# A change to a kernel

A Trainium2 kernel in raw Bass. Each change is traced through the code before it is run; then its result is given, and at the end why.

## The inputs

From the reference program:

~~~python
kernel_name = 'mk_macaron_d1_jaxref_r4_d4a4eb'
~~~

The reference program's inputs, by name, type and shape:

~~~text
L0_attn_x: float32 [2, 2048, 256]
L0_attn_norm_w: float32 [256]
L0_attn_W_in: float32 [1024, 256]
L0_attn_conv_w: float32 [512, 1, 4]
L0_attn_conv_b: float32 [512]
L0_attn_W_dt: float32 [512, 512]
L0_attn_b_dt: float32 [512]
L0_attn_W_B: float32 [16, 512]
L0_attn_W_C: float32 [16, 512]
L0_attn_A_log: float32 [512, 16]
L0_attn_D_param: float32 [512]
L0_attn_W_out: float32 [256, 512]
L0_attn_residual_scale: float32 []
L0_ffn_w1: float32 [1024, 256]
L0_ffn_b1: float32 [1024]
L0_ffn_w2: float32 [256, 1024]
L0_ffn_b2: float32 [256]
~~~

## The kernel

This version passes the check below. Parts that the changes do not touch are left out, as marked.

~~~python
import math
from collections import namedtuple
from contextlib import ExitStack
import concourse.bass as bass
from concourse import mybir
F32 = mybir.dt.float32
F32R = mybir.dt.float32r
ALU = mybir.AluOpType
ACT = mybir.ActivationFunctionType
AX = mybir.AxisListType
P = 128
B, L, D = 2, 2048, 256
E = 512
N = 16
H = 1024
TAPS = 4
KD, KE, KH = D // P, E // P, H // P
TT = 256
TILES = L // TT
G = B * TT // P
COLS = B * TT
S = 10
W = S + 1
ROWS = KE * B * N
CB = 12
CT = CB * S
BLOCKS = -(-L // S)
# ... lines 28 to 30 left out
A_HALF = 5.0
DTA_HALF = 8.0
SHARP = 0.5
# ... lines 34 to 40 stand in the diff
    own, first, second = areas
    RING, GF, XT = 4, 4, 3
    LAST = TILES - 1
    psT, psR, psD = banks[:, 0:2], banks[:, 2:6], banks[:, 6:8]
    psN = psT.rearrange("p k (h d) -> p (k h) d", d=D)
# ... lines 46 to 65 left out
    bcs = second.put("bcs", [2 * N, COLS])
# ... lines 67 to 81 left out
        sem(n) for n in ("raw1_in", "raw2_in", "w1n_in", "w2n_in", "b_in", "p_in", "padded"))
    filled, consts, set_up, pad_zero, halo_done = (
        sem(n) for n in ("filled", "consts", "set_up", "pad_zero", "halo_done"))
    signs, sums, means = (sem(n) for n in ("signs", "sums", "means"))
    xn_ready, t1_done, hi_ready, lo_ready = (sem(n) for n in ("xn_ready", "t1_done", "hi_ready", "lo_ready"))
    ring_done, ring_read = sem("ring_done"), sem("ring_read")
# ... lines 88 to 92 left out
    th_ready, dt_ready, u_ready = sem("th_ready"), sem("dt_ready"), sem("u_ready")
    r_out, sg_out, bc_out, dt_out, u_out = (sem(n) for n in ("r_out", "sg_out", "bc_out", "dt_out", "u_out"))
    x_in = [sem(f"x_in{q}") for q in range(XT)]
    xc_out = [sem(f"xc_out{q}") for q in range(2)]
    order = [("up", i, m) for i in range(2) for m in range(KH)]
    for i in range(TILES):
# ... lines 99 to 109 stand in the diff
        return bass.ds(i * TT, TT)
    def store(sp, name, tile, done, i):
        sp.dma_start(dram[name][:, :, steps(i)],
                     tile.rearrange("p a (b t) -> p (a b) t", b=B)).then_inc(done, 16)
    def store_dt_u(sp, i):
        sp.wait_ge(dt_ready, i + 1)
# ... lines 116 to 121 stand in the diff
            dve.wait_ge(dt_out, 16 * i)
        dve.tensor_scalar(dt[:], v[:], DT_HALF / SHARP, DT_MID, ALU.mult, ALU.add).then_inc(dt_ready, 1)
        dve.wait_ge(dt_ready, i + 1)
        if i >= 1:
            dve.wait_ge(u_out, 16 * i)
        dve.tensor_tensor(u[:], dt[:], xc[:, i % 2], ALU.mult).then_inc(u_ready, 1)
    def sync(sp, scan, post):
# ... lines 129 to 142 left out
            sp.dma_start(dram["bc"][:, :, steps(i)],
                         bcs[:].rearrange("p (b t) -> p b t", b=B)).then_inc(bc_out, 16)
# ... lines 145 to 152 left out
        for dst, src in ((win[:], dram["winT"].rearrange("(k p) m -> p k m", p=P)),
                         (convw[:], dram["convw"]), (convb[:], dram["convb"]),
                         (normw[:], dram["normw"]), (bdt[:], dram["bdt"]),
                         (wdt[:], dram["wdtT"].rearrange("(k p) m -> p k m", p=P)),
                         (wbc[:], dram["wbcT"].rearrange("(k p) m -> p k m", p=P))):
# ... lines 158 to 162 left out
        sp.dma_start(dram["dt"][:, :, L:LP], zero).then_inc(padded, 16)
        sp.dma_start(dram["u"][:, :, L:LP], zero).then_inc(padded, 16)
        sp.dma_start(dram["bc"][:, :, L:LP], zero[0:2 * N, 0:B, :]).then_inc(padded, 16)
        for b in range(B):
            sp.dma_start(dram["ub"][b, L:L + S].rearrange("t v x -> (t v) x"),
                         pad[0:S * SPLITS].rearrange("p a c -> p (a c)")[:, 0:ROW]).then_inc(padded, 16)
        store_r(0)
        for i in range(TILES):
            if i + XT < TILES:
                load_x(i + XT, 0, 1)
            if i >= 1:
                store_bc(i - 1)
# ... lines 175 to 180 stand in the diff
            store(sp, "sg", sg[:], sg_out, i)
            if i >= 1:
                store_dt_u(sp, i - 1)
            if i == 4:
                scan.load_piece(sp, 0)
            if i < LAST:
# ... lines 187 to 192 stand in the diff
                scan.load_first(sp)
        store_bc(LAST)
    def gpsimd(pool, scan):
        pool.memset(w.ident[:], 0.0).then_inc(filled, 1)
        pool.memset(w.mhalf[:], -0.5).then_inc(filled, 1)
        pool.wait_ge(filled, 2)
        pool.affine_select(out=w.ident[:], in_=w.ident[:], compare_op=ALU.not_equal, fill=1.0,
# ... lines 200 to 205 left out
        def norm2(i):
# ... lines 207 to 218 left out
            pool.tensor_tensor(s2[:], ln2.mv[:, :, 0], ln2.rs[:], ALU.mult).then_inc(ln2_steps, 1)
            pool.wait_ge(ln2_steps, 2 * i + 2)
            for k in range(G):
                pool.tensor_scalar(r[:, k, :], x1[:, k, :], s1[:, k:k + 1], s2[:, k:k + 1],
                                   ALU.mult, ALU.subtract).then_inc(r_ready, 1)
        rstd1(0)
        rstd1(1)
        norm2(0)
        for i in range(TILES):
            if i + 2 < TILES:
# ... lines 229 to 236 stand in the diff
            if n >= RING:
                pe.wait_ge(ring_read, n - RING + 1)
            return psR[:, n % RING, :]
        def turn_xn(i):
            pe.wait_ge(xn_ready, G * (i + 1))
            for k in range(KD):
                for q in range(G):
                    mm = pe.transpose(psT[:, k, q * P:(q + 1) * P], xn[:, q, k * P:(k + 1) * P], w.ident[:])
                mm.then_inc(t1_done, 1)
        def up(i):
            pe.wait_ge(hi_ready, KD * (i + 1))
            pe.wait_ge(lo_ready, KD * (i + 1))
            for m in range(KH):
                out = fill(("up", i, m))
                for k in range(KD):
                    for half in range(2):
                        mm = pe.matmul(out, w.s1[:, k, m * P:(m + 1) * P], xT[:, half, k, :],
                                       start=(k == 0 and half == 0), stop=(k == KD - 1 and half == 1))
                mm.then_inc(ring_done, 1)
        def down(i):
# ... lines 257 to 260 left out
            for d in range(KD):
                for k in range(KH):
                    if d == 0:
                        pe.wait_ge(split_lo, KH * i + k + 1)
                    for half in range(2):
                        mm = pe.matmul(psD[:, d, :], w.s2[:, k, d * P:(d + 1) * P], g[:, half, k, :],
                                       start=(k == 0 and half == 0), stop=(k == KH - 1 and half == 1))
                mm.then_inc(dn_done, 1)
        def turn_y(i):
# ... lines 270 to 272 left out
            for q in range(G):
                for d in range(KD):
                    mm = pe.transpose(psN[:, q, d * P:(d + 1) * P], yT[:, d, q * P:(q + 1) * P], w.ident[:])
            mm.then_inc(t2_done, 1)
        def turn_zn(i):
            pe.wait_ge(zn_ready, G * (i + 1))
            pe.wait_ge(x1_ready, i + 1)
            for k in range(KD):
                for q in range(G):
                    mm = pe.transpose(psT[:, k, q * P:(q + 1) * P], zn[:, q, k * P:(k + 1) * P], w.ident[:])
                mm.then_inc(t3_done, 1)
        def project(i, kind, m0):
            for m in range(KE):
                out = fill((kind, i, m))
                for k in range(KD):
                    mm = pe.matmul(out, win[:, k, (m0 + m) * P:(m0 + m + 1) * P], zT[:, k, :],
                                   start=(k == 0), stop=(k == KD - 1))
                mm.then_inc(ring_done, 1)
        def project_dt(i, m0, m1):
            for m in range(m0, m1):
                out = fill(("dt", i, m))
                for k in range(KE):
                    mm = pe.matmul(out, wdt[:, k, m * P:(m + 1) * P], xc[:, i % 2, k, :],
                                   start=(k == 0), stop=(k == KE - 1))
                mm.then_inc(ring_done, 1)
        def project_bc(i):
            out = fill(("bc", i, 0))
            for k in range(KE):
# ... lines 301 to 306 stand in the diff
        up(0)
        turn_xn(1)
        pe.wait_ge(signs, 2)
# ... lines 310 to 313 left out
        for i in range(TILES):
            turn_zn(i)
            if i >= 1:
# ... lines 317 to 322 stand in the diff
                turn_xn(i + 2)
            project(i, "gate", KE)
            if i < LAST:
                down(i + 1)
            pe.wait_ge(xc_ready, 2 * (i + 1))
            project_dt(i, 0, 1)
            if i < LAST:
# ... lines 330 to 337 stand in the diff
            act.wait_ge(ring_done, n + 1)
            return psR[:, n % RING, :]
        def high_x(i):
            for k in range(KD):
                act.wait_ge(t1_done, KD * i + k + 1)
                act.activation(xT[:, 0, k, :], psT[:, k, :], ACT.Copy).then_inc(hi_ready, 1)
        def gelus(i, m0, m1):
            for m in range(m0, m1):
                src = held(("up", i, m))
                if i * KH + m >= GF:
                    act.wait_ge(split_lo, i * KH + m - GF + 1)
                act.activation(gf[:, m % GF, :], src, ACT.Gelu, bias=w.b1[:, m:m + 1],
                               scale=w.a1[:, m:m + 1]).then_inc(ring_read, 1)
# ... lines 351 to 361 left out
        def copy_x(i, m0, m1):
            act.wait_ge(halo_done, i + 1)
            for m in range(m0, m1):
                src = held(("x", i, m))
# ... lines 366 to 375 left out
        def silu_gate(i):
            if i >= 1:
                act.wait_ge(sg_out, 16 * i)
            for m in range(KE):
                src = held(("gate", i, m))
                act.activation(sg[:, m, :], src, ACT.Silu).then_inc(ring_read, 1)
        def softplus(i, m0, m1):
            if i >= 1:
                act.wait_ge(dt_ready, i)
            for m in range(m0, m1):
                src = held(("dt", i, m))
                act.activation(v[:, m, :], src, ACT.Softplus, bias=bdt[:, m:m + 1]).then_inc(ring_read, 1)
        def tanh_v(i):
            act.wait_ge(ring_read, use["dt", i, KE - 1] + 1)
            act.activation(v[:], v[:], ACT.Tanh, scale=SHARP / (DT_HALF + 1e-8),
                           bias=dtbias[:]).then_inc(th_ready, 1)
        def copy_bc(i):
            src = held(("bc", i, 0))
            if i == LAST:
# ... lines 395 to 401 stand in the diff
        act.dma_start(w1n[:, 4:8], dram["w1"][H // 2:H].rearrange("(m p) k -> p m k", p=P)).then_inc(w1n_in, 16)
        act.wait_ge(raw1_in, 32)
# ... lines 404 to 418 left out
        for i in range(TILES):
            copy_z(i)
# ... lines 421 to 431 stand in the diff
                copy_x(i, 1, 2)
                scan.tanhs(act, 0, 16, 18)
# ... lines 434 to 439 stand in the diff
            if i + 2 < TILES:
                high_x(i + 2)
            silu_xc(i)
            silu_gate(i)
            if i < LAST:
# ... lines 445 to 447 left out
            if i < LAST:
# ... lines 449 to 452 left out
            if i < LAST - 1:
                softplus(i, 0, KE)
            if i == LAST - 1:
                act.wait_ge(t2_done, TILES)
                act.wait_ge(x1_ready, TILES)
                scan.tanhs(act, 0, 0, 8)
                softplus(i, 0, KE)
        scan.tanhs(act, 0, 33, 52)
        scan.squares(act, 0)
        scan.squares(act, 1)
# ... lines 463 to 469 stand in the diff
            if i >= 1:
                dve.wait_ge(t1_done, KD * i)
            for k in range(G):
                dve.tensor_scalar(xn[:, k, :], xt[:, i % XT, k, :], ln1.mv[:, k, 0:1], ln1.rs[:, k:k + 1],
                                  ALU.subtract, ALU.mult).then_inc(xn_ready, 1)
# ... lines 475 to 512 left out
        def convolve(i):
# ... lines 514 to 516 left out
            for c0 in range(0, KE, 2):
                for tap in range(TAPS):
                    for c in (c0, c0 + 1):
# ... lines 520 to 524 left out
                        src = xbuf[:, c, :, tap:tap + TT]
# ... lines 526 to 554 left out
        dve.tensor_scalar(w.b2[:], w.b2[:], 0.5, None, ALU.mult).then_inc(means, 1)
# ... lines 556 to 562 left out
        for i in range(TILES):
            if i + 2 < TILES:
# ... lines 565 to 571 stand in the diff
            if i + 2 < TILES:
                low_x(i + 2)
            if i < LAST:
                residual(i + 1)
            if i >= 1:
# ... lines 577 to 587 stand in the diff
UNITS = NB * B
QB = 4
QUADS = -(-NB // QB)
CQ = CB // QB
NCH = KE * N
RING = 4
DB = 16
GR = NCH // DB
# ... lines 596 to 598 left out
DRING = 6
URING = 4
# ... lines 601 to 608 stand in the diff
    return FB if c == 0 else DB
def first_of(c):
# ... lines 611 to 625 stand in the diff
    ones = own.put("sc_ones", [P, P])
    sq = own.put("sc_sq", [P, B, NCH])
    ss = own.put("sc_ss", [P, B])
    qs = own.put("qs", [P, B])
    rc = own.put("rc", [P, B])
    u0 = own.put("u0", [P, KE * B, 2])
    b0 = own.put("b0", [P, B, N, 2])
    tb = first.put("tb", [P, DB, DB, B, GR, S])
    decay = second.put("decay", [P, DRING, NCH * W])
    h = second.put("h", [P, 2, B, NCH, W])
    hc = second.put("hc", [P, 2, ROWS, QB * S])
    assert second.offset <= pre.dt_place
# ... lines 638 to 645 stand in the diff
    bc_in = [sem(f"bc_in{q}") for q in range(RING)]
# ... lines 647 to 654 stand in the diff
    y_out = [sem(f"y_out{q}") for q in range(2)]
    def inp(m):
        return psI[m % B].rearrange("p (r e) -> p r e", e=W)
    HR = NCH // 2
    def state(m):
        return h[:, (m // B) % 2, m % B]
    def tanh_rows(c, r):
        k, i = r // GR, r % GR
        held = tb[:, 0:blocks_of(c), k] if c % 2 == 0 else tb[:, k, 0:blocks_of(c)]
        return held[:, :, :, i, :]
# ... lines 665 to 667 left out
    def tile_of(t):
        return min(t // TT, TILES - 1)
    def relayout(sp, c):
        sp.wait_ge(pre.bc_out, 16 * (tile_of((c + 1) * CT) + 1))
        for b in range(B):
            sp.dma_start(
                dram["blk"][c * CB:(c + 1) * CB, b, :, :].rearrange("k n t -> n k t"),
                dram["bc"][N:2 * N, b, c * CT:(c + 1) * CT].rearrange("n (k t) -> n k t", t=S)
# ... lines 676 to 689 stand in the diff
                     dram["ub"][b, j * S + 1:(j + 1) * S + 1].rearrange("t v x -> (t v) x")
                     ).then_inc(ub_in[m % URING], 16)
    def load_first(sp):
# ... lines 693 to 697 left out
        for b in range(B):
            sp.dma_start(b0[:, b], dram["bc"][0:N, b:b + 1, 0:2].rearrange("n b t -> b n t")
                         .broadcast_to([P, N, 2])).then_inc(s_in, 16)
# ... lines 701 to 704 left out
    def load_units(sp):
        sp.wait_ge(ub_zero, URING)
        for m in range(URING):
# ... lines 708 to 755 stand in the diff
        n = P // S * S
        dve.tensor_reduce(residue[:], w.ident[:, 0:n].rearrange("p (k r) -> p r k", r=S), AX.X, ALU.add
                          ).then_inc(mask_steps, 1)
        dve.wait_ge(mask_steps, 1)
        dve.tensor_tensor(residue[:, 0:P - n], residue[:, 0:P - n], w.ident[:, n:P], ALU.add).then_inc(mask_steps, 1)
        dve.memset(mask[:], 0.0).then_inc(ub_zero, 1)
        dve.wait_ge(mask_steps, 2)
        dve.wait_ge(ub_zero, URING + 1)
        for g in range(S // 2):
            shift = (g * P - 1) % S
            dve.tensor_copy(mask[:, g, 1:1 + shift], residue[:, S - shift:S]).then_inc(mask_steps, 1)
            dve.tensor_copy(mask[:, g, 1 + shift:W], residue[:, 0:S - shift]).then_inc(mask_steps, 1)
    def sync(sp, pre, post):
        def store_y(c, quads):
            sp.wait_ge(y_copied, c * CQ + quads)
            sp.dma_start(dram["y"][:, :, c * CT:c * CT + quads * QB * S],
                         yc[:, c % 2, :, 0:quads * QB * S]).then_inc(y_out[c % 2], 16)
        after = {piece_unit(k) // 2: k for k in range(B, PIECES)}
        for j in range(NB):
            c, k = j // CB, j % CB
            dc, dk = chunk_of(j)
# ... lines 777 to 784 stand in the diff
                if m < UNITS:
                    load_unit(sp, m)
            if j - 1 in after and after[j - 1] + 1 < PIECES:
                load_piece(sp, after[j - 1] + 1)
            if j - 2 in after:
                store_piece(sp, after[j - 2])
            if j + RING - 1 < NB:
                if (j + RING - 1) % CB == 0:
                    sp.wait_ge(blk_out, ((j + RING - 1) // CB + 1) * 32)
                if j > 0:
                    sp.wait_ge(hc_ready, 2 * j * B)
                load_bc(sp, j + RING - 1)
            if k == QB + 2 and c > 0:
                store_y(c - 1, CQ)
            if dc == DCHUNKS - 1 and dk in (3, 5, 6, 8, 10, 11, 13, 14):
                sp.wait_ge(decay_ready, (j - 1) * B)
                post.fetch(sp, dk // 10, {3: "y", 5: "xc", 6: "sg", 8: "r", 10: "y", 11: "xc", 13: "sg", 14: "r"}[dk])
        last = (QUADS - 1) // CQ
        if (NB - 1) % CB < QB + 2:
            store_y(last - 1, CQ)
        store_y(last, QUADS - last * CQ)
    def gpsimd(pool):
# ... lines 807 to 813 left out
        def weigh(m, x):
            j, b = m // B, m % B
            pl, kh = j // QB, KE // 2
# ... lines 817 to 819 left out
            if b == 0 and x == 0 and j % QB == 0 and pl >= 2:
                pool.wait_ge(y_summed, pl - 1)
            pool.tensor_tensor(
                hc[:, pl % 2, x * kh * B * N:(x + 1) * kh * B * N, j % QB * S:(j % QB + 1) * S]
                .rearrange("p (c b n) e -> p c b n e", c=kh, b=B)[:, :, b],
# ... lines 825 to 831 stand in the diff
        pool.wait_ge(pre.sg_out, 16 * TILES)
        pool.wait_ge(pre.xc_out[0], 16 * TILES // 2)
        pool.wait_ge(pre.u_ready, TILES - 1)
        for m in range(UNITS):
            if B <= m + 1 < UNITS:
# ... lines 837 to 844 stand in the diff
            pe.wait_ge(sq_ready, m + 1)
            if m >= 1:
                pe.wait_ge(q_held, m)
            pe.matmul(psQ[:, b:b + 1], ones[:], ss[:, b:b + 1], start=True, stop=True).then_inc(sum_ready, 1)
        def inputs(m):
            pe.wait_ge(ub_in[m % URING], 16 * (m // URING + 1))
            for c in range(KE):
                if m >= B and c % (KE // 2) == 0:
                    pe.wait_ge(h_ready[c // (KE // 2)], m + 1)
                mm = pe.matmul(psI[m % B][:, c * N * W:(c + 1) * N * W], ub[m % URING][:, c * P:(c + 1) * P],
                               ub[m % URING][:, E:], start=True, stop=True)
            mm.then_inc(inp_ready, 1)
# ... lines 857 to 868 stand in the diff
        pieces = {piece_unit(k): k for k in range(B, PIECES)}
        each = N // (QB * B)
        pe.wait_ge(consts, 1)
        pe.wait_ge(pre.zT_ready, KD * TILES)
        pe.wait_ge(pre.yT_ready, KD * TILES)
        pe.wait_ge(ut_lo, B)
        inputs(0)
        inputs(1)
        pe.wait_ge(pre.ring_read, len(pre.order))
        for m in range(B):
            total(m)
# ... lines 880 to 897 stand in the diff
        act.wait_ge(a_in, 16)
        act.activation(a16[:], a16[:], ACT.Tanh, scale=SHARP / (A_HALF + 1e-8)).then_inc(a_steps, 1)
        act.wait_ge(a_steps, 1)
        act.activation(a16[:], a16[:], ACT.Exp, scale=A_HALF / SHARP).then_inc(a_steps, 1)
    def decay_scale(dve):
        dve.wait_ge(a_steps, 2)
        dve.tensor_scalar(a16[:], a16[:], -SHARP / (DTA_HALF + 1e-8), None, ALU.mult).then_inc(a_steps, 1)
    def tanhs(act, c, lo, hi):
        if lo == 0:
            act.wait_ge(dt_in[c % 2], 16 * (c // 2 + 1))
            if c == 0:
                act.wait_ge(a_steps, 3)
        for r in range(lo, hi):
            if c >= 1 and r // GR < blocks_of(c - 1):
                act.wait_ge(decay_ready, (first_of(c - 1) + r // GR + 1) * B)
            k = r // N
            act.activation(
                tanh_rows(c, r),
                dtc[:, c % 2, k * B:(k + 1) * B, 0:blocks_of(c) * S].rearrange("p b (k e) -> p k b e", e=S),
                ACT.Tanh, scale=a16[:, r:r + 1]).then_inc(tanh_done, 1)
    def squares(act, m):
# ... lines 919 to 925 left out
    def scalar(act, pre):
        def decays(m):
# ... lines 928 to 933 left out
            act.activation(
                decay[:, m % DRING].rearrange("p (g i e) -> p g i e", g=DB, e=W)[:, :, :, 1:],
                tanh_block(j, b), ACT.Exp, scale=DTA_HALF / SHARP).then_inc(decay_ready, 1)
        def copy_y(p):
# ... lines 938 to 949 stand in the diff
            if c + 1 >= DCHUNKS:
                return c + 1, []
            half = [k * GR + i for i in range(GR)][m % B * 2:m % B * 2 + 2]
            if k == blocks_of(c) - 1:
                half = [k * GR + i for i in range(GR)] if m % B == 0 else []
            if m == 0:
                half = list(range(GR)) + half
            spare = FB * GR + m - 1
            if c == 0 and FB * GR <= spare < NCH:
                half.append(spare)
            return c + 1, half
        pieces = {piece_unit(k): k for k in range(B, PIECES)}
        for m in range(AHEAD):
            decays(m)
        for m in range(UNITS):
            c, rows = rows_at(m)
            if m == 1:
                act.wait_ge(pre.r_out, 32 * TILES)
            if m + B < UNITS:
                squares(act, m + B)
            for r in rows:
# ... lines 971 to 980 stand in the diff
        def clamp(m):
            b = m % B
            dve.wait_ge(sum_ready, m + 1)
            dve.tensor_scalar(qs[:, b:b + 1], psQ[:, b:b + 1], 3.0e38, 1.0, ALU.min, ALU.max).then_inc(q_held, 1)
        def carry(m):
# ... lines 986 to 988 left out
            dve.tensor_scalar(inp(m)[:, :, 0], state(m - B)[:, :, S], rc[:, b:b + 1], None, ALU.mult
                              ).then_inc(carry_ready, 1)
        def scan(m, x):
# ... lines 992 to 996 left out
            half = slice(x * HR * W, (x + 1) * HR * W)
# ... lines 998 to 1005 left out
        for b in range(B):
            for x in range(2):
                kh = slice(x * KE // 2, (x + 1) * KE // 2)
                dve.tensor_tensor(
# ... lines 1010 to 1012 left out
                    b0[:, b, :, 0].unsqueeze(1).broadcast_to([P, KE // 2, N]),
                    ALU.mult).then_inc(h_ready[x], 1)
        dve.wait_ge(zeroed, 1)
        pre.dt_u(dve, TILES - 1)
        pieces = {piece_unit(k): k for k in range(B, PIECES)}
        clamp(0)
        clamp(1)
        for m in range(UNITS):
            carry(m)
            scan(m, 0)
# ... lines 1023 to 1038 stand in the diff
    own, first, second = areas
    GF, MID, LAST = 4, 6, TILES - 1
    psT, psX, psM, psD = banks[:, 0:2], banks[:, 2:4].rearrange("p k (h d) -> p (k h) d", d=D), banks[:, 4:6], banks[:, 6:8]
    dpar = own.put("dpar", [P, KE])
    rscale = own.put("rscale", [P, 1])
    ln = Rows(own, sem, "q_ln")
    ys, xc, sg, r = [], [], [], []
    for q in range(2):
        ys.append(first.put(f"q_ys{q}", [P, KE, COLS]))
        xc.append(first.put(f"q_xc{q}", [P, KE, COLS]))
# ... lines 1049 to 1065 left out
    stored = [sem(f"stored{q}") for q in range(2)]
    def steps(i):
        return bass.ds(i * TT, TT)
# ... lines 1069 to 1121 left out
    def project(pe, i, q, k0, k1):
# ... lines 1123 to 1128 left out
        for k in range(k0, k1):
            mm = pe.matmul(psX[:, q, :], ys[i % 2][:, k, q * P:(q + 1) * P], wout[:, k, :],
# ... lines 1131 to 1133 left out
    def tensor(pe):
        def turn_xn(i):
            pe.wait_ge(xn_ready, G * (i + 1))
            for k in range(KD):
                for q in range(G):
                    mm = pe.transpose(psT[:, k, q * P:(q + 1) * P], xn[:, q, k * P:(k + 1) * P], w.ident[:])
                mm.then_inc(t1_done, 1)
        def up(i, m0, m1):
            pe.wait_ge(hi_ready, KD * (i + 1))
            pe.wait_ge(lo_ready, KD * (i + 1))
            for m in range(m0, m1):
                if i * KH + m >= 2:
                    pe.wait_ge(gelu_done, i * KH + m - 1)
                for k in range(KD):
                    for half in range(2):
                        mm = pe.matmul(psM[:, m % 2, :], w.s1[:, k, m * P:(m + 1) * P], xT[:, half, k, :],
# ... lines 1150 to 1318 left out
    def put(self, name, shape, dtype=F32):
        place = self.part(-(-4 * math.prod(shape[1:]) // 32) * 32)
        return self.nc.alloc_sbuf_tensor_at(name, shape, dtype, offset=place)
# ... lines 1322 to 1333 left out
        self.ident = area.put("w_ident", [P, P])
# ... lines 1335 to 1349 left out
def build(nc, dram, out):
    def scratch(name, shape):
        return nc.dram_tensor(f"scratch_{name}", shape, F32, kind="Internal").ap()
    dram = dict(dram)
# ... lines 1354 to 1360 left out
    dram["ub"] = nc.dram_tensor("scratch_ub", (B, L + 2 * S, SPLITS, ROW), F32, kind="Internal").ap()
    dram["r"] = scratch("r", (B, L, D))
    with ExitStack() as ctx:
        def sem(name):
            return ctx.enter_context(nc.semaphore(name))
        start = -(-nc.sbuf_base // 64) * 64
        own = Area(nc, start, nc.sbuf_usable_end - start)
# ... lines 1368 to 1370 left out
        banks = ctx.enter_context(nc.psum_tensor("banks", [P, 8, COLS], F32))
        w = FfnWeights(own)
        pre = pre_stage(nc, dram, w, areas(), banks, sem)
        scan = scan_stage(nc, dram, w, areas(), banks, sem, pre)
# ... lines 1375 to 1402 left out
def kernel(L0_attn_x, L0_attn_norm_w, L0_attn_W_in, L0_attn_conv_w, L0_attn_conv_b, L0_attn_W_dt, L0_attn_b_dt,
# ... lines 1404 to 1424 left out
    arrays, dram = {}, {}
    for name, x in ins.items():
        x = np.ascontiguousarray(x)
        arrays[f"in_{name}"] = x
        dram[name] = nc.dram_tensor(f"in_{name}", x.shape, mybir.dt.from_np(x.dtype), kind="ExternalInput").ap()
# ... lines 1430 to 1433 left out
~~~

## The check

Each version is built for the chip and then run in the instruction-level simulator with its race detector on. The run must end, and the outputs must be finite and agree with the reference within bounds. A version can fail by a data race, a semaphore race, a deadlock, NaN or inf, wrong values, a read of memory that it has not written, or a refusal by the build. The simulator fills memory that was never written with NaN and refuses most reads of bytes that still belong to an earlier tile.

## Change 1, to the kernel above

~~~diff
--- before.py
+++ after.py
@@ -34,7 +34,7 @@
 CLAMP = 20.0
 FIRST = 80 * 1024
 SECOND = 88160
-Pre = namedtuple("Pre", """sync gpsimd tensor scalar vector dt_u store_dt_u order turn_of
+Pre = namedtuple("Pre", """sync gpsimd tensor scalar vector dt_u store_last stored order turn_of
     ring_done ring_read sg_out xc_out r_out u_out dt_out bc_out u_ready r_ready x1_ready t2_done t3_done conv_steps xc_ready
     zT_ready yT_ready dt_place""")
 def pre_stage(nc, dram, w, areas, banks, sem):
@@ -99,11 +99,13 @@
         if i >= 1:
             order.append(("bc", i - 1, 0))
         order += [("x", i, m) for m in range(KE)]
+        if i >= 1:
+            order.append(("bt", i - 1, 0))
         if 1 <= i < LAST:
             order += [("up", i + 1, m) for m in range(KH)]
         order += [("gate", i, m) for m in range(KE)]
         order += [("dt", i, m) for m in range(KE)]
-    order.append(("bc", TILES - 1, 0))
+    order += [("bc", TILES - 1, 0), ("bt", TILES - 1, 0)]
     use = {what: n for n, what in enumerate(order)}
     CONV = KE * TAPS
     def steps(i):
@@ -116,6 +118,14 @@
         store(sp, "dt", dt[:], dt_out, i)
         sp.wait_ge(u_ready, i + 1)
         store(sp, "u", u[:], u_out, i)
+    def store_last(sp, k):
+        name, tile, ready, done = ("dt", dt, dt_ready, dt_out) if k < KE else ("u", u, u_ready, u_out)
+        c = k % KE
+        sp.wait_ge(ready, LAST + 1)
+        sp.dma_start(dram[name][:, c * B:(c + 1) * B, steps(LAST)],
+                     tile[:, c, :].rearrange("p (b t) -> p b t", b=B)).then_inc(done, 16)
+    def stored(i):
+        return 16 * (i + 1) if i < LAST else 16 * (LAST + KE)
     def dt_u(dve, i):
         dve.wait_ge(th_ready, i + 1)
         if i >= 1:
@@ -175,6 +185,8 @@
             if i in (6, 7):
                 scan.load_piece(sp, i - 5)
                 scan.store_piece(sp, i - 6)
+            if i >= 2:
+                scan.store_b(sp, i - 2)
             sp.wait_ge(xc_ready, 2 * (i + 1))
             store(sp, "xc", xc[:, i % 2], xc_out[i % 2], i)
             sp.wait_ge(ring_read, use["gate", i, KE - 1] + 1)
@@ -187,6 +199,7 @@
                 store_r(i + 1)
             else:
                 scan.load_units(sp)
+                scan.store_b(sp, LAST - 1)
             if i == 3:
                 post.load_params(sp)
                 sp.wait_ge(padded, 80)
@@ -229,8 +242,8 @@
                 rstd1(i + 2)
             if i + 1 < TILES:
                 norm2(i + 1)
-            if i in (6, 7):
-                scan.mask_piece(pool, i - 6)
+            if i >= 1:
+                scan.spread_b(pool, i - 1, 0, G)
     def tensor(pe, scan):
         def fill(what):
             n = use[what]
@@ -301,6 +314,12 @@
                 mm = pe.matmul(out[0:2 * N, :], wbc[:, k, :], xc[:, i % 2, k, :],
                                start=(k == 0), stop=(k == KE - 1))
             mm.then_inc(ring_done, 1)
+        def turn_b(i):
+            out = fill(("bt", i, 0))
+            pe.wait_ge(ring_read, use["bc", i, 0] + 1)
+            for q in range(G):
+                mm = pe.transpose(out[:, q * N:(q + 1) * N], bcs[0:N, q * P:(q + 1) * P], w.ident[0:N, 0:N])
+            mm.then_inc(ring_done, 1)
         pe.wait_ge(consts, 1)
         turn_xn(0)
         pe.wait_ge(signs, 1)
@@ -317,6 +336,8 @@
                 project_bc(i - 1)
             pe.wait_ge(zT_ready, KD * (i + 1))
             project(i, "x", 0)
+            if i >= 1:
+                turn_b(i - 1)
             if 1 <= i < LAST:
                 up(i + 1)
             if i + 2 < TILES:
@@ -330,8 +351,9 @@
                 turn_y(i + 1)
             project_dt(i, 1, KE)
             if i in (5, 6):
-                scan.turn_piece(pe, i - 5, psD.rearrange("p k c -> p (k c)"))
+                scan.turn_piece(pe, i - 5, psD[:, 0])
         project_bc(LAST)
+        turn_b(LAST)
     def scalar(act, scan, post):
         def held(what):
             n = use[what]
@@ -395,7 +417,13 @@
                 act.wait_ge(ring_read, use["bc", i, 0])
             if i >= 1:
                 act.wait_ge(bc_out, 16 * i)
+                act.wait_ge(ring_done, use["bt", i - 1, 0] + 1)
             act.activation(bcs[:], src[0:2 * N, :], ACT.Copy).then_inc(ring_read, 1)
+        def copy_bt(i):
+            src = held(("bt", i, 0))
+            if i == LAST:
+                act.wait_ge(ring_read, use["bt", i, 0])
+            scan.copy_bt(act, i, src[:, 0:G * N], ring_read)
         act.dma_start(xt[:, 0, 2:4, :], dram["x"][1, steps(0), :].rearrange("(h p) d -> p h d", p=P)
                       ).then_inc(x_in[0], 16)
         act.dma_start(raw1[:, 1], dram["w1T"][P:2 * P]).then_inc(raw1_in, 16)
@@ -421,11 +449,13 @@
             if i == LAST:
                 scan.tanhs(act, 0, 8, 14)
             if i in (6, 7):
-                scan.high_piece(act, i - 6, psD.rearrange("p k c -> p (k c)"))
+                scan.high_piece(act, i - 6, psD[:, 0])
             if i >= 1:
                 copy_bc(i - 1)
             if i < LAST:
                 copy_x(i, 0, KE)
+                if i >= 1:
+                    copy_bt(i - 1)
             else:
                 copy_x(i, 0, 1)
                 scan.tanhs(act, 0, 14, 16)
@@ -434,6 +464,7 @@
                 copy_x(i, 2, 3)
                 scan.tanhs(act, 0, 18, 20)
                 copy_x(i, 3, KE)
+                copy_bt(i - 1)
                 scan.tanhs(act, 0, 20, 33)
             if 1 <= i < LAST:
                 gelus(i + 1, 0, KH)
@@ -463,7 +494,9 @@
         softplus(LAST, 0, KE)
         tanh_v(LAST)
         copy_bc(LAST)
-        scan.tanhs(act, 0, 52, KE * N)
+        scan.tanhs(act, 0, 52, 54)
+        copy_bt(LAST)
+        scan.tanhs(act, 0, 54, KE * N)
     def vector(dve, scan, post):
         def apply1(i):
             dve.wait_ge(ln1.rstd_ready, i + 1)
@@ -565,7 +598,7 @@
                 stats1(i + 2)
                 apply1(i + 2)
             if i in (6, 7):
-                scan.low_piece(dve, i - 6, psD.rearrange("p k c -> p (k c)"))
+                scan.low_piece(dve, i - 6, psD[:, 0])
             convolve(i)
             if 1 <= i < LAST:
                 split_g(i + 1, 0, KH)
@@ -577,11 +610,12 @@
                 dt_u(dve, i - 1)
             if i < LAST:
                 apply2(i + 1)
+            if i == 0:
+                scan.masks(dve)
             if i == 4:
                 scan.decay_scale(dve)
-                scan.masks(dve)
                 post.residual_steps(dve)
-    return Pre(sync, gpsimd, tensor, scalar, vector, dt_u, store_dt_u, order, use,
+    return Pre(sync, gpsimd, tensor, scalar, vector, dt_u, store_last, stored, order, use,
                ring_done, ring_read, sg_out, xc_out, r_out, u_out, dt_out, bc_out, u_ready, r_ready, x1_ready, t2_done,
                t3_done, conv_steps, xc_ready, zT_ready, yT_ready, dt_place)
 NB = BLOCKS
@@ -601,8 +635,11 @@
 PIECES = B * L // P
 SPLITS = 4
 ROW = E + N * W
+LAST_EVEN = (UNITS - 6) // (QB * B) - 2
+assert LAST_EVEN % 2 == 0
 Scan = namedtuple("Scan", """sync gpsimd tensor scalar vector load_first load_units tanhs decay_rates decay_scale masks
-    decay_ready y_out y_copied squares load_piece turn_piece high_piece low_piece mask_piece store_piece ut_lo""")
+    decay_ready y_out y_copied squares load_piece turn_piece high_piece low_piece store_piece ut_lo
+    spread_b store_b copy_bt b_split""")
 def chunk_of(j):
     return (0, j) if j < FB else (1 + (j - FB) // DB, (j - FB) % DB)
 def blocks_of(c):
@@ -611,15 +648,20 @@
     return 0 if c == 0 else FB + (c - 1) * DB
 def piece_unit(k):
     return 12 * (k - B) + 2
+def y_bank(p):
+    return 2 if p % B == 0 and p <= LAST_EVEN else 5
+def y_before(p):
+    return p - 2 if p <= LAST_EVEN + 1 else p - 1
 def scan_stage(nc, dram, w, areas, banks, sem, pre):
     own, first, second = areas
     dtc = own.put("dtc", [P, 2, KE * B, DB * S])
     bc = [own.put(f"bc{q}", [P, B, N, S]) for q in range(RING)]
     ub = [own.put(f"ub{q}", [P, ROW], F32R) for q in range(URING)]
     piece = own.put("piece", [P, KE, P])
-    piece_b = own.put("piece_b", [2 * N, P])
-    turned = own.put("turned", [P, 2, E + N], F32R)
-    spread = own.put("spread", [P, 2, N, W], F32R)
+    turned = own.put("turned", [P, 2, E], F32R)
+    bt = own.put("bt", [P, G, N])
+    bts = own.put("bts", [P, 2, G, N], F32R)
+    spread = own.put("spread", [P, 2, 2, N, W], F32R)
     residue = own.put("residue", [P, S])
     mask = own.put("mask", [P, S // 2, W])
     a16 = own.put("a16", [P, NCH])
@@ -638,8 +680,7 @@
     yc = second.put("yc", [P, 2, KE * B, CT])
     EDGE = COLS - 2 * N * W
     psI = [q.rearrange("p k c -> p (k c)")[:, EDGE:EDGE + NCH * W] for q in (banks[:, 0:2], banks[:, 6:8])]
-    psT = banks[:, 2:4].rearrange("p k c -> p (k c)")
-    psQ, psY = banks[:, 4], banks[:, 5]
+    psT, psQ = banks[:, 3], banks[:, 4]
     a_in, s_in, blk_out, consts = sem("a_in"), sem("s_in"), sem("blk_out"), sem("s_consts")
     dt_in = [sem(f"dt_in{q}") for q in range(2)]
     ub_in = [sem(f"ub_in{q}") for q in range(URING)]
@@ -647,8 +688,9 @@
     zeroed, a_steps, tanh_done, decay_ready = (sem(n) for n in ("s_zeroed", "a_steps", "tanh_done", "decay_ready"))
     inp_ready, carry_ready = sem("inp_ready"), sem("carry_ready")
     h_ready = [sem(f"h_ready{x}") for x in range(2)]
-    piece_in, ut_done, ut_hi, ut_lo, spread_done, ub_out = (
-        sem(n) for n in ("piece_in", "ut_done", "ut_hi", "ut_lo", "spread_done", "ub_out"))
+    piece_in, ut_done, ut_hi, ut_lo, ut_out = (
+        sem(n) for n in ("piece_in", "ut_done", "ut_hi", "ut_lo", "ut_out"))
+    b_split, spread_done, b_out = (sem(n) for n in ("b_split", "spread_done", "b_out"))
     ub_zero, mask_steps = sem("ub_zero"), sem("mask_steps")
     sq_ready, sum_ready, q_held = (sem(n) for n in ("sq_ready", "sum_ready", "q_held"))
     norm_ready, hc_ready, y_summed, y_copied = (sem(n) for n in ("norm_ready", "hc_ready", "y_summed", "y_copied"))
@@ -676,14 +718,16 @@
             ).then_inc(blk_out, 16)
     def load_dt(sp, c):
         t0, n = first_of(c) * S + 1, blocks_of(c) * S
-        sp.wait_ge(pre.dt_out, 16 * (tile_of(t0 + n - 1) + 1))
+        sp.wait_ge(pre.dt_out, pre.stored(tile_of(t0 + n - 1)))
         sp.dma_start(dtc[:, c % 2, :, 0:n], dram["dt"][:, :, t0:t0 + n]).then_inc(dt_in[c % 2], 16)
     def load_bc(sp, j):
         sp.dma_start(bc[j % RING][:], dram["blk"][j:j + 1].rearrange("o b n t -> o (b n t)")
                      .broadcast_to([P, B * N * S])).then_inc(bc_in[j % RING], 16)
     def load_unit(sp, m):
         j, b = m // B, m % B
-        sp.wait_ge(ub_out, 64 * (B * (min((j + 1) * S, L - 1) // P) + b + 1))
+        t = min((j + 1) * S, L - 1)
+        sp.wait_ge(ut_out, 32 * (B * (t // P) + b + 1))
+        sp.wait_ge(b_out, 2 * G * 16 * (t // TT + 1))
         if m >= URING:
             sp.wait_ge(inp_ready, m - URING + 1)
         sp.dma_start(ub[m % URING][0:SPLITS * S, :].bitcast(F32),
@@ -708,48 +752,60 @@
             load_unit(sp, m)
     def load_piece(sp, k):
         t, b = k // B * P, k % B
-        sp.wait_ge(pre.u_out, 16 * (t // TT + 1))
-        sp.wait_ge(pre.bc_out, 16 * (t // TT + 1))
+        sp.wait_ge(pre.u_out, pre.stored(t // TT))
         if k >= 1:
             sp.wait_ge(ut_done, k)
         sp.dma_start(piece[:], dram["u"].rearrange("p (c b) t -> p c b t", b=B)[:, :, b, t:t + P]).then_inc(piece_in, 16)
-        sp.dma_start(piece_b[:], dram["bc"][:, b, t:t + P]).then_inc(piece_in, 16)
     def turn_piece(pe, k, out):
-        pe.wait_ge(piece_in, 32 * (k + 1))
+        pe.wait_ge(piece_in, 16 * (k + 1))
         if k >= 1:
             pe.wait_ge(ut_lo, k)
         for c in range(KE):
-            pe.transpose(out[:, c * P:(c + 1) * P], piece[:, c, :], w.ident[:])
-        pe.transpose(out[:, E:E + 2 * N], piece_b[:], w.ident[0:2 * N, 0:2 * N]).then_inc(ut_done, 1)
+            mm = pe.transpose(out[:, c * P:(c + 1) * P], piece[:, c, :], w.ident[:])
+        mm.then_inc(ut_done, 1)
     def high_piece(act, k, src):
         act.wait_ge(ut_done, k + 1)
         if k >= 1:
-            act.wait_ge(ub_out, 64 * k)
-            act.wait_ge(spread_done, k)
-        act.activation(turned[:, 0, :], src[:, 0:E + N], ACT.Copy).then_inc(ut_hi, 1)
+            act.wait_ge(ut_out, 32 * k)
+        act.activation(turned[:, 0, :], src, ACT.Copy).then_inc(ut_hi, 1)
     def low_piece(dve, k, src):
         dve.wait_ge(ut_hi, k + 1)
-        dve.tensor_tensor(turned[:, 1, :], src[:, 0:E + N], turned[:, 0, :].bitcast(F32), ALU.subtract).then_inc(ut_lo, 1)
-    def mask_piece(pool, k):
-        pool.wait_ge(ut_lo, k + 1)
-        if k == 0:
-            pool.wait_ge(mask_steps, 2 + 2 * (S // 2))
-        if k >= 1:
-            pool.wait_ge(ub_out, 64 * k)
-        pool.tensor_tensor(
-            spread[:], turned[:, :, E:].bitcast(F32).unsqueeze(3).broadcast_to([P, 2, N, W]),
-            mask[:, k // B % (S // 2)].unsqueeze(1).unsqueeze(1).broadcast_to([P, 2, N, W]),
-            ALU.mult).then_inc(spread_done, 1)
+        dve.tensor_tensor(turned[:, 1, :], src, turned[:, 0, :].bitcast(F32), ALU.subtract).then_inc(ut_lo, 1)
     def store_piece(sp, k):
         t, b = k // B * P, k % B
-        rows = dram["ub"][b, t:t + P].rearrange("t (r h) x -> t r h x", h=2)
         sp.wait_ge(ut_lo, k + 1)
         for r in range(2):
-            sp.dma_start(rows[:, r, :, 0:E], turned[:, :, 0:E].bitcast(F32)).then_inc(ub_out, 16)
-        sp.wait_ge(spread_done, k + 1)
-        for half in range(2):
-            sp.dma_start(rows[:, :, half, E:], spread[:].bitcast(F32).rearrange("p r n e -> p r (n e)")
-                         ).then_inc(ub_out, 16)
+            sp.dma_start(dram["ub"][b, t:t + P, 2 * r:2 * r + 2, 0:E], turned[:].bitcast(F32)).then_inc(ut_out, 16)
+    def copy_bt(act, i, src, read):
+        if i >= 1:
+            act.wait_ge(b_split, 2 * i)
+        act.activation(bt[:].rearrange("p q n -> p (q n)"), src, ACT.Copy).then_inc(read, 1)
+    def spread_b(pool, i, q0, q1):
+        if q0 == 0:
+            pool.wait_ge(pre.ring_read, pre.turn_of["bt", i, 0] + 1)
+            if i >= 1:
+                pool.wait_ge(spread_done, G * i)
+            pool.tensor_copy(bts[:, 0], bt[:]).then_inc(b_split, 1)
+            pool.wait_ge(b_split, 2 * i + 1)
+            pool.tensor_tensor(bts[:, 1], bt[:], bts[:, 0].bitcast(F32), ALU.subtract).then_inc(b_split, 1)
+            pool.wait_ge(b_split, 2 * i + 2)
+            if i == 0:
+                pool.wait_ge(mask_steps, 2 + 2 * (S // 2))
+        for q in range(q0, q1):
+            if G * i + q >= 2:
+                pool.wait_ge(b_out, 2 * 16 * (G * i + q - 1))
+            pool.tensor_tensor(
+                spread[:, q % 2], bts[:, :, q].bitcast(F32).unsqueeze(3).broadcast_to([P, 2, N, W]),
+                mask[:, (i * TT // P + q % 2) % (S // 2)].unsqueeze(1).unsqueeze(1).broadcast_to([P, 2, N, W]),
+                ALU.mult).then_inc(spread_done, 1)
+    def store_b(sp, i):
+        for q in range(G):
+            t = i * TT + q % 2 * P
+            sp.wait_ge(spread_done, G * i + q + 1)
+            for half in range(2):
+                sp.dma_start(
+                    dram["ub"][q // 2, t:t + P].rearrange("t (r h) x -> t r h x", h=2)[:, :, half, E:],
+                    spread[:, q % 2].bitcast(F32).rearrange("p r n e -> p r (n e)")).then_inc(b_out, 16)
     def masks(dve):
         for q in range(URING):
             dve.memset(ub[q][:].bitcast(F32), 0.0).then_inc(ub_zero, 1)
@@ -777,8 +833,10 @@
             if dk == 1 and dc + 2 < DCHUNKS:
                 sp.wait_ge(tanh_done, (dc + 1) * NCH)
                 load_dt(sp, dc + 2)
-            if j == 4:
-                pre.store_dt_u(sp, TILES - 1)
+            if 1 <= j <= 2 * KE:
+                pre.store_last(sp, j - 1)
+            if j == 10:
+                store_b(sp, TILES - 1)
             if k == 1 and c + 2 < CHUNKS:
                 relayout(sp, c + 2)
             for m in ((j + 1) * B + URING - B, (j + 1) * B + URING - B + 1):
@@ -825,7 +883,6 @@
                 state(m)[:, x * HR:(x + 1) * HR, 0:S].rearrange("p (c n) e -> p c n e", c=kh),
                 bc[j % RING][:, b].unsqueeze(1).broadcast_to([P, kh, N, S]),
                 ALU.mult).then_inc(hc_ready, 1)
-        pieces = {piece_unit(k): k for k in range(B, PIECES)}
         norm(0)
         norm(1)
         pool.wait_ge(pre.ring_read, len(pre.order))
@@ -837,8 +894,8 @@
                 norm(m + 1)
             weigh(m, 0)
             weigh(m, 1)
-            if m - 1 in pieces:
-                mask_piece(pool, pieces[m - 1])
+            if m in (8, 10, 12, 14):
+                spread_b(pool, TILES - 1, m // 2 - 4, m // 2 - 3)
     def tensor(pe, post):
         def total(m):
             b = m % B
@@ -857,12 +914,12 @@
         def readout(p, n0, n1):
             if n0 == 0:
                 pe.wait_ge(hc_ready, 2 * min((p + 1) * QB * B, UNITS))
-                if p >= 1:
-                    pe.wait_ge(y_copied, p)
+                if y_before(p) >= 0:
+                    pe.wait_ge(y_copied, y_before(p) + 1)
             wide = min(QB, NB - p * QB) * S
             for n in range(n0, n1):
                 rhs = hc[:, p % 2].rearrange("p (c n) t -> p c n t", n=N)[:, :, n, 0:wide]
-                mm = pe.matmul(psY[:, 0:KE * B * wide], w.ident[:], rhs,
+                mm = pe.matmul(banks[:, y_bank(p), 0:KE * B * wide], w.ident[:], rhs,
                                start=(n == 0), stop=(n == N - 1))
             if n1 == N:
                 mm.then_inc(y_summed, 1)
@@ -880,18 +937,20 @@
         for m in range(UNITS):
             if m + B < UNITS:
                 total(m + B)
-                inputs(m + B)
-            if m in pieces:
-                turn_piece(pe, pieces[m], psT)
             if m >= UNITS - 6:
                 q, k = (m - UNITS + 6) // 2, (m - UNITS + 6) % 2 * (KE // 2)
                 pe.wait_ge(ut_lo, PIECES)
+                pe.wait_ge(y_copied, LAST_EVEN + 1)
                 post.project(pe, 0, q, k, k + KE // 2)
             if m == UNITS - 1:
                 post.project(pe, 0, G - 1, 0, KE)
             p, part = m // (QB * B) - 1, m % (QB * B)
             if p >= 0:
                 readout(p, part * each, (part + 1) * each)
+            if m + B < UNITS:
+                inputs(m + B)
+            if m in pieces:
+                turn_piece(pe, pieces[m], psT)
         for p in range(UNITS // (QB * B) - 1, QUADS):
             readout(p, UNITS % (QB * B) * each if p == UNITS // (QB * B) - 1 else 0, N)
     def decay_rates(act):
@@ -938,12 +997,12 @@
             wide = min(QB, NB - p * QB) * S
             c, o = p // CQ, p % CQ * QB * S
             if p == 0:
-                act.wait_ge(pre.dt_out, 16 * TILES)
+                act.wait_ge(pre.dt_out, pre.stored(TILES - 1))
             if p % CQ == 0 and c >= 2:
                 act.wait_ge(y_out[c % 2], 16 * (c // 2))
             act.wait_ge(y_summed, p + 1)
             act.activation(yc[:, c % 2, :, o:o + wide],
-                           psY[:, 0:KE * B * wide].rearrange("p (c t) -> p c t", t=wide),
+                           banks[:, y_bank(p), 0:KE * B * wide].rearrange("p (c t) -> p c t", t=wide),
                            ACT.Copy).then_inc(y_copied, 1)
         def rows_at(m):
             c, k = chunk_of((m + AHEAD - B) // B)
@@ -971,10 +1030,10 @@
                 tanhs(act, c, r, r + 1)
             if m + AHEAD < UNITS:
                 decays(m + AHEAD)
-            if m % (QB * B) == 0 and m >= 2 * QB * B:
+            if m % (QB * B) == 1 and m >= 2 * QB * B:
                 copy_y(m // (QB * B) - 2)
-            if m in pieces:
-                high_piece(act, pieces[m], psT)
+            if m - 1 in pieces:
+                high_piece(act, pieces[m - 1], psT)
         for p in range((UNITS - 1) // (QB * B) - 1, QUADS):
             copy_y(p)
     def vector(dve, pre, post):
@@ -1023,16 +1082,16 @@
             if B <= m + 1 < UNITS:
                 clamp(m + 1)
             scan(m, 1)
-            if m - 1 in pieces:
-                low_piece(dve, pieces[m - 1], psT)
+            if m - 2 in pieces:
+                low_piece(dve, pieces[m - 2], psT)
             k = UNITS - m
             if k in (18, 16, 14, 12):
                 post.skip(dve, 0, (18 - k) // 2)
             if k in (11, 10, 9, 8):
                 post.gate(dve, 0, 11 - k)
     return Scan(sync, gpsimd, tensor, scalar, vector, load_first, load_units, tanhs, decay_rates, decay_scale, masks,
-                decay_ready, y_out, y_copied, squares, load_piece, turn_piece, high_piece, low_piece, mask_piece,
-                store_piece, ut_lo)
+                decay_ready, y_out, y_copied, squares, load_piece, turn_piece, high_piece, low_piece,
+                store_piece, ut_lo, spread_b, store_b, copy_bt, b_split)
 Post = namedtuple("Post", """sync gpsimd tensor scalar vector load_params fetch project residual_scale residual_steps
     skip gate""")
 def post_stage(nc, dram, out, w, areas, banks, sem, pre, scan):
~~~

### Trace

1. The hunks, in order.
   - Pre tuple: `store_last stored` replace `store_dt_u`.
   - `order`: adds `bt` entries after `x` and at the end (ring banks 2..5).
   - `store_last`/`stored`: the last tile's dt and u go out in 4 DMAs each.
   - Pre sync: `store_b(i - 2)` for i>=2, and `store_b(LAST - 1)` at the end.
   - Pre gpsimd: `spread_b(i - 1, 0, G)` replaces `mask_piece`.
   - Pre tensor: `turn_b`; pieces go to `psD[:, 0]` (bank 6).
   - Pre scalar: `copy_bt`, and a new wait in `copy_bc`.
   - Pre vector: `masks` moves to i=0.
   - Scan constants: `LAST_EVEN`, `y_bank` (banks 2 and 5), `y_before`.
   - Scan buffers: `turned` shrinks, `bt` and `bts` are new, `spread` gets two slots, `piece_b` goes; `psT` is bank 3.
   - Semaphores: `ub_out` becomes `ut_out`, `b_out` and `b_split`.
   - Scan sync: `store_last` at j=1..8, `store_b(TILES - 1)` at j=10.
   - Scan gpsimd: `spread_b(TILES - 1, ...)` at m=8, 10, 12, 14.
   - Scan tensor: `inputs` and `turn_piece` move after `readout`; new `y_copied` waits.
   - Scan scalar and vector: `copy_y`, `high_piece` and `low_piece` run one unit later.

2. Does the ring order still match both engines? PE at tile i issues bc(i-1), x(i), bt(i-1), up(i+1), gate, dt. ACT reads copy_bc, copy_x, copy_bt, gelus, silu_gate, softplus. At LAST, `copy_bt(i - 1)` follows `copy_x(i, 3, KE)`; the tail is dt, bc, bt on both. The orders match.

3. Are `bcs` and `bt` guarded? `turn_b` waits `ring_read` for bc, and `copy_bc` waits `ring_done` for bt(i-1) before overwriting `bcs`. The transposes read [16,128] with a 16x16 identity and fill 64 columns of one bank. `copy_bt` waits `b_split` 2i, which is after Pool's last read of `bt`. Both buffers are covered.

4. Does the layout stay right? Column chunk q of COLS holds batch q//2 and time half q%2. `store_b` writes `ub[q // 2, t:t + P]` with t = 256i + 128(q%2), and the mask index is 2i + q%2, equal to the old t//P. `ub` rows r,h keep their meaning. The values agree.

5. `stored`: tiles below 7 give 16(i+1). The last gives 16*(7+4) = 176, which is 7*16 + 4*16. `dt_u(7)` waits `dt_out` at 112 before the last dt is ready and `u_out` at 112 before the last u is ready, so on each semaphore earlier stores have landed before any split store. The arithmetic holds.

6. PSUM use in the scan: even p up to LAST_EVEN = (410-6)//8 - 2 = 48 uses bank 2, the others bank 5. `y_before(49)` = 47, `y_before(50)` = 49, `y_before(51)` = 50, each the previous user of that bank. `post.project` from m=404 writes bank 2 after `y_copied` 49, and `copy_y(48)` runs at ACT m=401. Bank 3 is guarded by `ut_lo` PIECES. At m=408 PE waits `y_copied` 50, which ACT gives at m=409 from `y_summed` 50, complete at PE m=407. No cycle arises there.

7. `masks` at i=0 writes `ub`, `residue` and `mask`, which lie in the own area, and reads `w.ident`. DVE has by then consumed results of PE transposes, which follow PE's `consts` wait. The printed lines give an order. Own grows by 1536 bytes (bt 256, bts 512, spread 1408, less 512 and 128); the total cannot be formed.

8. `b_out` as a counter: piece n = 4i+q adds 32, and Pool waits `2 * 16 * (G * i + q - 1)` before rewriting slot q%2. Pieces n-2 and n-1 can be in flight together. The Trainium skill, on DMA: Bandwidth & Descriptors, says two DMAs in flight sharing one semaphore can pass a wait early, and that completion is not FIFO per issuing engine. At q=2 of tile 0 the wait for 32 could be met by piece 1's stores. `blk_out` in the passing code has the same shape, so whether the detector flags this is uncertain. It remains a possible fault.

9. Can Pool's wait be served during the pre stage? At Pool iteration i, `spread_b(i - 1)` with q=2 needs piece 4(i-1), stored by SP at iteration i+1. SP there first needs `copy_bc(i)`, which needs `turn_zn(i+1)` and so `norm2(i+1)`; Pool issued that before spreading. At SP i=6, `store_piece(0)` needs DVE's `low_piece` at iteration 6, reachable. At i=7 SP runs `load_units`, needing `b_out` 128 and `ut_out` 64, then `store_b(6)`. Pool's iteration 7 ends. `b_out` reaches 28*32 = 896.

10. Can it be served in the scan? Pool at m=8 runs q=0 (n=28, wait 32*27 = 864); m=10 runs q=1 (n=29, wait 896). Both pass. At m=12, after `weigh(12, 0)` and `weigh(12, 1)`, q = 12//2-4 = 2, n=30, and the wait is 32*29 = 928. Only `store_b(TILES - 1)` can raise `b_out` past 896, and SP issues it at `if j == 10`.

11. Does SP reach j=10? Each j ends with `sp.wait_ge(hc_ready, 2 * j * B)`, that is 4j, before `load_bc(sp, j + RING - 1)`; j+3 < 205 holds. `hc_ready` rises by 2 per unit in `weigh`, on Pool. Pool stopped at m=12 has done units 0..12, so `hc_ready` = 26. SP passes j=6 (24) and stops at j=7, which needs 28. Unit 13 needs Pool past m=12, which needs `b_out` 928, which needs SP at j=10. The cycle is closed.

12. Could another line break it? The printed `store_b` calls are tiles 0..5, tile 6 and j=10; no other line printed increments `b_out`. The omitted lines of `weigh` come before its increment, and the printed `weigh` calls add exactly two per unit. SP is one in-order stream, so j=10 cannot overtake j=7. The cycle stands on every schedule.

13. Weighing: the shared `b_out` count of step 8 is possible; the Pool and SP cycle of steps 10 and 11 is certain. The forecast is a hang early in the scan, with Pool at m=12 and SP at j=7.

Verdict before the run: it deadlocks (chance of passing: 4 in 100).

### Result

The version failed with a semaphore race.

~~~text
SemaphoreRace: Pool (I-3001) waits for semaphore $186 b_out >= 32, which can be met by SP (I-219) (incremented it to 16), SP (I-220) (incremented it to 32) and also by SP (I-222) (incremented it to 48), SP (I-223) (incremented it to 64): on hardware the wait may pass after either.
~~~

## Trying a fix

Step 8 found it: Pool's `b_out >= 32` is satisfiable by I-219 and I-220 or by I-222 and I-223. Each `spread` slot needs its own count, in `load_unit` too. Steps 10 and 11 add a deadlock; SP's last `store_b` must come earlier.

~~~diff
--- before.py
+++ after.py
@@ -691,5 +691,6 @@
     piece_in, ut_done, ut_hi, ut_lo, ut_out = (
         sem(n) for n in ("piece_in", "ut_done", "ut_hi", "ut_lo", "ut_out"))
-    b_split, spread_done, b_out = (sem(n) for n in ("b_split", "spread_done", "b_out"))
+    b_split, spread_done = sem("b_split"), sem("spread_done")
+    b_out = [sem(f"b_out{q}") for q in range(2)]
     ub_zero, mask_steps = sem("ub_zero"), sem("mask_steps")
     sq_ready, sum_ready, q_held = (sem(n) for n in ("sq_ready", "sum_ready", "q_held"))
@@ -728,5 +729,6 @@
         t = min((j + 1) * S, L - 1)
         sp.wait_ge(ut_out, 32 * (B * (t // P) + b + 1))
-        sp.wait_ge(b_out, 2 * G * 16 * (t // TT + 1))
+        for done in b_out:
+            sp.wait_ge(done, G * 16 * (t // TT + 1))
         if m >= URING:
             sp.wait_ge(inp_ready, m - URING + 1)
@@ -794,5 +796,5 @@
         for q in range(q0, q1):
             if G * i + q >= 2:
-                pool.wait_ge(b_out, 2 * 16 * (G * i + q - 1))
+                pool.wait_ge(b_out[q % 2], 2 * 16 * ((G * i + q) // 2))
             pool.tensor_tensor(
                 spread[:, q % 2], bts[:, :, q].bitcast(F32).unsqueeze(3).broadcast_to([P, 2, N, W]),
@@ -806,5 +808,5 @@
                 sp.dma_start(
                     dram["ub"][q // 2, t:t + P].rearrange("t (r h) x -> t r h x", h=2)[:, :, half, E:],
-                    spread[:, q % 2].bitcast(F32).rearrange("p r n e -> p r (n e)")).then_inc(b_out, 16)
+                    spread[:, q % 2].bitcast(F32).rearrange("p r n e -> p r (n e)")).then_inc(b_out[q % 2], 16)
     def masks(dve):
         for q in range(URING):
@@ -836,5 +838,5 @@
             if 1 <= j <= 2 * KE:
                 pre.store_last(sp, j - 1)
-            if j == 10:
+            if j == 6:
                 store_b(sp, TILES - 1)
             if k == 1 and c + 2 < CHUNKS:
~~~

Each slot gains 32 per piece and 64 per tile, and its next store follows Pool's wait for the full earlier count, so no later increment can fill a wait. SP reaches j=6 once unit 9 is weighed. Units 14 and 15 are then already loaded, so Pool can reach m=14 while SP stands in `store_b`. One more semaphore, the unseen space total and left-out waits remain risks; a pass is somewhat more likely than not. Chance of passing: 64 in 100.

The patched version passed the check.

The run confirms the patched version as a whole; it was not run on a chip. Splitting `b_out` cures the race, and moving the store from j=10 to j=6 breaks the cycle of steps 10 and 11 on paper, but no run tested either hunk alone. After the move SP stands inside `store_b` at j=6 until Pool spreads the last piece at m=14, and issues no later load meanwhile.

## Why change 1 failed

The Trainium skill, on DMA: Bandwidth & Descriptors, gives the deciding rule: when two DMAs in flight share one semaphore, a wait for the earlier one's count can pass before it has landed, because the later one's increments can fill the count; it advises one semaphore per in-flight slot. A chip could be harmed: Pool could overwrite slot 0 while piece 0's store still reads it. No chip run shows this. Before the change there was one `spread` buffer, and `mask_piece` waited for `ub_out` at `64 * k` before refilling it, so stores of two pieces never overlapped.

The trace in hindsight. Step 8 found the exact wait, the value 32 and the governing rule, then called the fault only possible because `blk_out` has a similar shape. That comparison decided nothing: `blk_out` is waited on by SP, which also issues its DMAs, and why it passes is not shown. The printed `store_b` has no wait between pieces except `spread_done`, which settles the case.

Step 13 then forecast the fault it held to be certain instead of the one met first, and so named a hang where the run reported a semaphore race. The race arises at tile 0 in the pre stage, long before Pool reaches m=12 of the scan.

Steps 10 to 12 recount correctly, but the deadlock was never run by itself: the race stopped the first run, and the try mended both. In the patched version tile 6 leaves each slot's count at 448. Pool's third piece of the last tile, at m=12, needs 480 on slot 0, which the first piece stored by SP at j=6 supplies.

To carry over. When a single buffer refilled after a full wait becomes two slots, check whether the slots' DMAs still share one completion semaphore while a wait asks for less than all issued increments. Rank that race by where it first occurs, ahead of a later deadlock.
